# A change to a kernel

A Trainium2 kernel in raw Bass. Each change is traced through the code before it is run; then its result is given, and at the end why.

## The inputs

From the reference program:

~~~python
kernel_name = 'mk_gps_d2_gnn_r8_052da7'
~~~

The reference program's inputs, by name, type and shape:

~~~text
x: float32 [6250, 256]
src: int32 [200000]
dst: int32 [200000]
edge_type_8: int32 [200000]
L0_gnn_Wp: float32 [256, 256]
L0_gnn_a_src: float32 [1, 8, 32]
L0_gnn_a_trg: float32 [1, 8, 32]
L0_gnn_Wskip: float32 [256, 256]
L0_gnn_bias: float32 [256]
L0_mix_Wq: float32 [256, 256]
L0_mix_Wk: float32 [256, 256]
L0_mix_Wv: float32 [256, 256]
L0_mix_Wm: float32 [256, 256]
L0_mix_W1: float32 [512, 512]
L0_mix_W2: float32 [512, 256]
L0_mix_g1: float32 [256]
L0_mix_b1: float32 [256]
L0_mix_g2: float32 [256]
L0_mix_b2: float32 [256]
L0_ffn_W_fx: float32 [256, 512]
L0_ffn_b_fx: float32 [512]
L0_ffn_W_x: float32 [256, 512]
L0_ffn_b_x: float32 [512]
L0_ffn_W_slice: float32 [64, 64]
L0_ffn_b_slice: float32 [64]
L0_ffn_W_q: float32 [64, 64]
L0_ffn_W_k: float32 [64, 64]
L0_ffn_W_v: float32 [64, 64]
L0_ffn_W_out: float32 [512, 256]
L0_ffn_b_out: float32 [256]
L0_ffn_temperature: float32 [1, 8, 1, 1]
L1_gnn_weight: float32 [8, 256, 256]
L1_gnn_bias: float32 [256]
L1_mix_Wqkv: float32 [768, 256]
L1_mix_bqkv: float32 [768]
L1_mix_Wproj: float32 [256, 256]
L1_mix_bproj: float32 [256]
L1_mix_temperature: float32 [1, 8, 1, 1]
L1_ffn_gate_w: float32 [256, 8]
L1_ffn_gate_b: float32 [8]
L1_ffn_W1: float32 [8, 256, 512]
L1_ffn_b1: float32 [8, 512]
L1_ffn_W2: float32 [8, 512, 256]
L1_ffn_b2: float32 [8, 256]
~~~

## The kernel

This version passes the check below. Parts that the changes do not touch are left out, as marked.

~~~python
import struct
from contextlib import ExitStack
import concourse.bass as bass
from concourse import mybir
ALU = mybir.AluOpType
ACT = mybir.ActivationFunctionType
AX = mybir.AxisListType
F32 = mybir.dt.float32
BF16 = mybir.dt.bfloat16
I32 = mybir.dt.int32
I16 = mybir.dt.int16
RMAX = bass.bass_isa.ReduceOp.max
N, C, E = 6250, 256, 200000
P = 125
NT = N // P
H, D = 8, 32
EC = E // P
LANES = 128
CH = (E + NT * (LANES - 1)) // LANES
G = 13
# ... lines 21 to 52 left out
def constants(nc, m):
    sb = m.sb
    m.ident = sb("ident", [128, 128], F32)
    m.ones = sb("ones", [128, 128], F32)
# ... lines 57 to 59 left out
    with m.block() as block:
        @block.gpsimd
        def _(pool):
            pool.memset(m.ident[:, :], 0.0).then_inc(m.s_const, 1)
            pool.memset(m.ones[:, :], 1.0).then_inc(m.s_const, 1)
            pool.memset(m.ones3[:, :], 1.0)
            pool.iota(m.count_p[:, :], [[1, P]], base=0, channel_multiplier=0,
                      allow_small_or_imprecise_dtypes=True)
            pool.wait_ge(m.s_const, 2)
            pool.affine_select(out=m.ident[:, :], in_=m.ident[:, :], compare_op=ALU.not_equal, fill=1.0,
                               base=0, pattern=[[-1, 128]], channel_multiplier=1)
# ... lines 71 to 124 left out
def sort_constants(nc, m, hold):
    m.spare_no = hold("spare_no", [128, NT, 2], I32)
    m.spare_node = hold("spare_node", [128, NT, 2], I32)
    p_i = hold("p_i", [128, 1], I32)
    bit = hold("bit", [128, 8], I32)
    sign = hold("sign", [128, 8], F32)
    s_iota = m.sem("s_sort_iota")
    with m.block() as block:
        @block.gpsimd
        def _(pool):
            pool.iota(p_i[:, :], [[0, 1]], base=0, channel_multiplier=1).then_inc(s_iota, 1)
            pool.iota(m.spare_no[:, :, :], [[0, NT], [128, 2]], base=0, channel_multiplier=1).then_inc(s_iota, 1)
            pool.iota(m.spare_node[:, :, :], [[128, NT], [0, 2]], base=NOBODY, channel_multiplier=0).then_inc(s_iota, 1)
# ... lines 138 to 155 left out
def sorts_and_rows(nc, m, a, row_i, node_f):
    with ExitStack() as ctx:
        sb, ps, sem = m.scope(nc, ctx)
        bits = lambda x: x.bitcast(I32)
# ... lines 160 to 167 left out
        s_fill, s_node_t, s_src = sem("se_s_fill"), sem("se_s_node_t"), sem("se_s_src")
# ... lines 169 to 190 left out
        key_a, key_b, key_c, tile_i = (pb(x, [P, EC], I32) for x in ("key_a", "key_b", "key_c", "tile_i"))
# ... lines 192 to 196 left out
        need = pb("need", [128, NT], I32)
        live = pb("live", [128, NT, 2], I32)
        spare = pb("spare", [128, NT, 2], I32)
        prep.close()
        early = ExitStack()
        eb = lambda name, shape: early.enter_context(nc.sbuf_tensor(name, shape, F32))
        prod = eb("prod", [128, 2, 2, C])
        xn = [eb(f"xn{u}", [P, C]) for u in range(2)]
# ... lines 205 to 247 left out
        with m.block() as block:
            @block.sync
            def _(sp):
                def sort_work():
                    sp.dma_start(key_a[:, :], a["src"].rearrange("(p j) -> p j", p=P)).then_inc(s_load, 16)
                    sp.dma_start(key_b[:, :], a["dst"].rearrange("(p j) -> p j", p=P)).then_inc(s_load, 16)
                    sp.dma_start(key_c[:, :], a["edge_type_8"].rearrange("(p j) -> p j", p=P)).then_inc(s_load, 16)
                    sp.dma_start(w_ps[:, :, 0:C], a["L0_gnn_Wp"].rearrange("(c p) n -> p c n", p=128)).then_inc(s_wp, 16)
                    sp.dma_start(w_ps[:, :, C:2 * C], a["L0_gnn_Wskip"].rearrange("(c p) n -> p c n", p=128)).then_inc(s_wp, 16)
                    sp.dma_start(w_kv[:, :, 0:C], a["L0_mix_Wk"].rearrange("(c p) n -> p c n", p=128)).then_inc(s_wp, 16)
                    sp.dma_start(w_kv[:, :, C:2 * C], a["L0_mix_Wv"].rearrange("(c p) n -> p c n", p=128)).then_inc(s_wp, 16)
                    sp.dma_start(a_row[:, 0, :], a["L0_gnn_a_src"].rearrange("a h f -> a (h f)").broadcast_to((128, C))).then_inc(s_wp, 16)
                    sp.dma_start(a_row[:, 1, :], a["L0_gnn_a_trg"].rearrange("a h f -> a (h f)").broadcast_to((128, C))).then_inc(s_wp, 16)
                    sp.dma_start(skip_b[:, :], a["L0_gnn_bias"].rearrange("(o c) -> o c", o=1)).then_inc(s_wp, 16)
                    sp.dma_start(w_q[:, :, :], a["L0_mix_Wq"].rearrange("(c p) n -> p c n", p=128)).then_inc(s_wq, 16)
                    sp.dma_start(w_m[:, :, :], a["L0_mix_Wm"].rearrange("(c p) n -> p c n", p=128)).then_inc(s_wq, 16)
                    sp.wait_ge(s_prep, 1)
                    sp.dma_start(key_c[:, :], a["dst"].rearrange("(p j) -> p j", p=P)).then_inc(s_load, 16)
                    sp.dma_start(key_b[:, :], a["src"].rearrange("(p j) -> p j", p=P)).then_inc(s_load, 16)
                    sp.dma_start(m.x[:, :, :], a["x"].rearrange("(t p) c -> p t c", p=P)).then_inc(s_x, 16)
                    for k in range(2 * COUNTED):
# ... lines 269 to 276 stand in the diff
                    sp.wait_ge(s_zero, 3)
                    sp.dma_start(m.table0[N:N + 1, :], pad_row[:, :]).then_inc(s_pad, 16)
                    sp.dma_start(w1[:, :, :], a["L0_mix_W1"].rearrange("(c p) n -> p c n", p=128)).then_inc(s_w1, 16)
                    sp.dma_start(w2[:, :, :], a["L0_mix_W2"].rearrange("(c p) n -> p c n", p=128)).then_inc(s_w1, 16)
                    for c in range(2):
                        sp.dma_start(gb[:, 0, c:c + 1], a["L0_mix_g1"][128 * c:128 * c + 128].rearrange("(p o) -> p o", o=1)).then_inc(s_w1, 16)
                        sp.dma_start(gb[:, 1, c:c + 1], a["L0_mix_b1"][128 * c:128 * c + 128].rearrange("(p o) -> p o", o=1)).then_inc(s_w1, 16)
                    sp.dma_start(gb2[:, 0, :], a["L0_mix_g2"].rearrange("(o c) -> o c", o=1).broadcast_to((P, C))).then_inc(s_w1, 16)
                    sp.dma_start(gb2[:, 1, :], a["L0_mix_b2"].rearrange("(o c) -> o c", o=1).broadcast_to((P, C))).then_inc(s_w1, 16)
                    for k in range(6):
                        yield
                    for n in range(NT):
                        yield
                        sp.wait_ge(s_act, n + 1)
                        sp.wait_ge(s_sc, n + 1)
                        sp.dma_start(m.table0[n * P:n * P + P, :], row[n % 2][:, :]).then_inc(s_out[n % 2], 16)
                        sp.dma_start(m.skip_rows[n * P:n * P + P, :], skip[n % 2][:, :]).then_inc(s_out[n % 2], 16)
                        yield
                    yield
                    sp.wait_ge(s_out[0], 16 * NT)
                    sp.wait_ge(s_out[1], 16 * NT)
                    sp.wait_ge(s_pad, 16)
                    yield
                weave(plan, sort=sort_work(), rows=row_work())
# ... lines 301 to 307 stand in the diff
                    dve.memset(pick[:, :, :], 0.0)
                    dve.drain()
                    dve.memset(pick[:, :, :].rearrange("p a b -> p (a b)")[:, 0:NT * NT:NT + 1], 1.0)
                    for s in range(2):
                        key, packed, shift, null_row = ((key_a, [key_b, key_c], 16, 0), (key_c, [key_b], 13, N))[s]
                        x = keys[2 * s]
                        dve.memset(x[:, :], struct.unpack("f", struct.pack("I", KEY_BIT | (NOWHERE << shift) | null_row))[0])
                        if s == 0:
                            dve.memset(row_i[:, CH:CH + G], 0)
                        dve.wait_ge(s_load, 48 + 32 * s)
                        dve.tensor_scalar(tile_i[:, :], key[:, :], -float(P // 2), 1.0 / P, ALU.add, ALU.mult)
                        dve.drain()
                        dve.tensor_copy(tile16[:, :], tile_i[:, :])
                        dve.scalar_tensor_tensor(out=key[:, :], in0=tile_i[:, :], scalar=float(128 - P), in1=key[:, :],
                                                 op0=ALU.mult, op1=ALU.add)
                        yield
                        if s == 0:
                            dve.scalar_tensor_tensor(out=packed[0][:, :], in0=packed[0][:, :], scalar=float(R),
# ... lines 326 to 341 left out
                        dve.tensor_scalar(wide[:, :], m.ones[0:NT, 0:128], count[:, 0:1], None, ALU.mult).then_inc(s_wide, 1)
# ... lines 343 to 348 left out
                        dve.tensor_scalar(need[:, :], need[:, :], LANES - 1, None, ALU.bitwise_and)
                        dve.drain()
                        dve.tensor_scalar(need[:, :], need[:, :], -1.0, float(LANES), ALU.mult, ALU.add)
                        dve.drain()
                        dve.tensor_scalar(need[:, :], need[:, :], LANES - 1, None, ALU.bitwise_and)
                        dve.drain()
                        dve.tensor_tensor(live[:, :, :], m.spare_no[:, :, :],
                                          need[:, :].unsqueeze(2).broadcast_to((128, NT, 2)), ALU.is_lt)
# ... lines 357 to 367 left out
                    for s in range(1):
# ... lines 369 to 444 left out
                        for h in range(2):
                            dve.tensor_scalar(bits(low), bits(buf[at][:, half * h:half * h + half]), shift, LANES - 1,
# ... lines 447 to 458 left out
                        dve.tensor_scalar(bits(buf[at][:, 0:CH]), bits(k[:, 0:CH]), shift, LANES - 1,
# ... lines 460 to 473 left out
                def row_work():
# ... lines 475 to 542 left out
                    for slot in range(-LEAD, SPAN * PAIRS + TAIL):
# ... lines 544 to 548 left out
                        if i is not None:
# ... lines 550 to 556 left out
                            for j, p_m in enumerate((p_a, p_kv)):
                                for g in range(2):
                                    ins = dve.tensor_tensor(
                                        mn[:, j, 128 * g:128 * g + 128].rearrange("p (h v) -> p h v", h=4),
                                        p_m[0:P, 132 * g:132 * g + 128].rearrange("p (h v) -> p h v", h=4),
                                        z[:, j, g, :].unsqueeze(2).broadcast_to((P, 4, 32)), ALU.mult)
# ... lines 563 to 576 left out
                        if i is not None:
# ... lines 578 to 580 left out
                            dve.tensor_tensor(hn[:, :, :], hn[:, :, :], gb2[:, 0, :].unsqueeze(1).broadcast_to((P, 2, C)),
                                              ALU.mult)
                            dve.tensor_tensor(m.x[:, 2 * i:2 * i + 2, :], m.x[:, 2 * i:2 * i + 2, :],
                                              gb2[:, 1, :].unsqueeze(1).broadcast_to((P, 2, C)), ALU.add)
# ... lines 585 to 602 left out
            def _(act):
# ... lines 604 to 627 left out
                def row_work():
# ... lines 629 to 635 left out
                    act.activation(xn[0][:, :], m.x[:, 0, :], ACT.Identity, scale=m.rstd[:, 0:1], bias=m.nmr[:, 0:1]
                                   ).then_inc(s_xn, 1)
                    yield
                    for n in range(NT):
# ... lines 640 to 642 left out
                        if n + 1 < NT:
                            act.activation(xn[1 - u][:, :], m.x[:, n + 1, :], ACT.Identity, scale=m.rstd[:, n + 1:n + 2],
# ... lines 645 to 722 left out
            def _(pe):
# ... lines 724 to 766 left out
                def row_work():
# ... lines 768 to 780 left out
                    for n in range(NT):
# ... lines 782 to 784 left out
                        for c in range(2):
                            mm = pe.transpose(p_t[:, c * P:c * P + P], xn[n % 2][:, c * 128:c * 128 + 128], m.ident[0:P, 0:P])
# ... lines 787 to 801 left out
                        pe.matmul(p_a[0:P, C:2 * C], m.ones[0:1, 0:P], skip_b[:, :], start=False, stop=False)
# ... lines 803 to 928 left out
def score_bounds(nc, m, acc, smax):
    with ExitStack() as ctx:
        sb, ps, sem = m.scope(nc, ctx)
# ... lines 932 to 936 left out
        with m.block() as block:
            @block.vector
            def _(dve):
# ... lines 940 to 952 left out
                dve.tensor_tensor(bound, m.score[:, :, H:2 * H], top[:, :].unsqueeze(1).broadcast_to((P, NT, H)), ALU.add)
# ... lines 954 to 973 left out
def attend(nc, m, row_i, node_f, acc, smax):
    with ExitStack() as ctx:
        sb, ps, sem = m.scope(nc, ctx)
# ... lines 977 to 997 left out
        with m.block() as block:
            @block.gpsimd
            def _(pool):
                pool.iota(minus_p[:, :], [[0, 1]], base=0, channel_multiplier=-1,
                          allow_small_or_imprecise_dtypes=True).then_inc(s_p, 1)
                for n in range(NG):
                    for q, gs in parts:
                        if n >= 3:
                            pool.wait_ge(s_agg, (n - 3) * G + gs[-1] + 1)
                        for g in gs:
                            pool.indirect_dma_start(out=rows[n % 3][:, g, :], out_offset=None, in_=m.table0,
                                                    in_offset=bass.IndirectOffsetOnAxis(ap=row_i[:, n * G + g:n * G + g + 1],
# ... lines 1010 to 1023 left out
            def _(act):
# ... lines 1025 to 1027 left out
                def one_hot_turned(n):
# ... lines 1029 to 1031 left out
                    act.activation(hot_t[:, :, :].rearrange("p g e -> p (g e)"), wide[n % 2][:, :], ACT.Relu, bias=m.ones[0:P, 0:1],
# ... lines 1033 to 1055 left out
            def _(dve):
                def one_hot(n, v, gs):
                    k = len(gs)
                    dve.tensor_tensor(hot[v][:, gs[0]:gs[0] + k, :], m.count_p[:, :].unsqueeze(1).broadcast_to((128, k, P)),
                                      node_f[:, bass.ds(n * G + gs[0], k)].unsqueeze(2).broadcast_to((128, k, P)),
# ... lines 1061 to 1088 left out
                def step(n, w, lap):
# ... lines 1090 to 1107 left out
                    def scale_rows(q):
                        gs = parts[q][1]
                        part = rows[v][:, gs[0]:gs[-1] + 1, :]
                        dve.tensor_tensor(part[:, :, 0:C].rearrange("p g (h f) -> p g h f", h=H),
                                          part[:, :, 0:C].rearrange("p g (h f) -> p g h f", h=H),
                                          part[:, :, C:TW].unsqueeze(3).broadcast_to((128, len(gs), H, D)),
# ... lines 1114 to 1162 left out
        sb, ps, sem = m.scope(nc, ctx)
# ... lines 1164 to 1184 left out
def attention_add(nc, m, a, acc, z):
    with ExitStack() as ctx:
        sb, ps, sem = m.scope(nc, ctx)
# ... lines 1188 to 1192 left out
        with m.block() as block:
# ... lines 1194 to 1205 left out
            def _(dve):
                for n in range(NT + 2):
# ... lines 1208 to 1213 left out
                    if n < NT:
                        dve.tensor_tensor(y[u][:, :].rearrange("p (h f) -> p h f", h=H),
                                          acc[:, n, 0:C].rearrange("p (h f) -> p h f", h=H),
                                          z[:, n, :].unsqueeze(2).broadcast_to((P, H, D)), ALU.mult)
# ... lines 1218 to 1231 left out
def slice_logits_weights(nc, m, a, w_log, b_log):
    with ExitStack() as ctx:
        sb, ps, sem = m.scope(nc, ctx)
# ... lines 1235 to 1248 left out
        with m.block() as block:
# ... lines 1250 to 1259 left out
            def _(dve):
# ... lines 1261 to 1265 left out
                dve.tensor_copy(b_x[:, :, :], b_x1[:, :].unsqueeze(2).broadcast_to((128, 4, 3)))
# ... lines 1267 to 1271 left out
                for c in range(2):
                    dve.tensor_tensor(w_log[:, c, :].rearrange("p (h g) -> p h g", h=H),
                                      p_w[c][:, :].rearrange("p (h g) -> p h g", h=H),
                                      temp[:, :].unsqueeze(2).broadcast_to((128, H, SL)), ALU.mult)
                b = b_all[:, :].rearrange("p (h g) -> p h g", h=H)
                dve.tensor_tensor(b, p_b[0:3, :].rearrange("p (h g) -> p h g", h=H),
                                  b_s[:, :].unsqueeze(1).broadcast_to((3, H, SL)), ALU.add)
                dve.drain()
                dve.tensor_tensor(b, b, temp[0:3, :].unsqueeze(2).broadcast_to((3, H, SL)), ALU.mult)
# ... lines 1281 to 1297 left out
def slice_weights(nc, m, w_log, b_log, swt, sx):
    with ExitStack() as ctx:
        sb, ps, sem = m.scope(nc, ctx)
        xn = [sb(f"sl_xn{u}", [P, C + 1], F32) for u in range(2)]
# ... lines 1302 to 1312 left out
        with m.block() as block:
            @block.scalar
            def _(act):
                act.wait_ge(s_zero, 1)
                def front(n, u):
                    if later(n):
                        act.wait_ge(s_sum, n - 1)
                    act.activation(xn[u][:, 0:C], m.x[:, n, :], ACT.Identity, scale=m.rstd[:, bass.ds(n, 1)],
# ... lines 1321 to 1333 left out
            def _(dve):
                for u in range(2):
                    dve.memset(xn[u][:, C:C + 1], 1.0)
                dve.memset(zero[:, :], 0.0)
                dve.drain().then_inc(s_zero, 1)
                def step(n, u):
# ... lines 1340 to 1346 left out
                    dve.tensor_tensor(e, l, top[:, :].unsqueeze(2).broadcast_to((P, H, SL)), ALU.subtract).then_inc(s_sub, 1)
# ... lines 1348 to 1352 left out
                    dve.tensor_tensor(e, e, total[:, :].unsqueeze(2).broadcast_to((P, H, SL)), ALU.mult).then_inc(s_sw, 1)
# ... lines 1354 to 1358 left out
            def _(pe):
# ... lines 1360 to 1362 left out
                def front(n, u):
# ... lines 1364 to 1366 left out
                    for c in range(2):
                        mm = pe.transpose(p_t[:, P * c:P * c + P], xn[u][:, 128 * c:128 * c + 128], m.ident[0:P, 0:P])
# ... lines 1369 to 1376 left out
                def step(n, u, last):
# ... lines 1378 to 1385 left out
                    for o in range(4):
                        mm = pe.matmul(p_s[o][:, 0:C + 1], w[u][:, 128 * o:128 * o + 128], xn[u][:, :],
# ... lines 1388 to 1390 left out
def slice_attention(nc, m, a, sx, w_back):
    with ExitStack() as ctx:
        sb, ps, sem = m.scope(nc, ctx)
# ... lines 1394 to 1407 left out
        wide = lambda x: x.unsqueeze(2).broadcast_to((64, H, 64))
        with m.block() as block:
# ... lines 1410 to 1418 left out
            def _(pe):
# ... lines 1420 to 1433 left out
                for h in range(H):
                    mm = pe.matmul(b[4][0:64, h:h + 1], norm[0:1, 64 * h:64 * h + 64], m.ones[0:1, 0:1], start=True, stop=True)
# ... lines 1436 to 1513 left out
        sb, ps, sem = m.scope(nc, ctx)
# ... lines 1515 to 1554 left out
def relation_table(nc, m, w, row_i, node_f):
    with ExitStack() as ctx:
        sb, ps, sem = m.scope(nc, ctx)
        bits = lambda x: x.bitcast(I32)
        Q = FS // 4
        xn = [sb(f"rt_xn{u}", [P, C], F32) for u in range(2)]
# ... lines 1561 to 1572 left out
        with m.block() as block:
# ... lines 1574 to 1583 left out
            def _(act):
                def norm(n):
                    if n >= 2:
                        act.wait_ge(s_tr, n - 1)
                    act.activation(xn[n % 2][:, :], m.x[:, n, :], ACT.Identity, scale=m.rstd[:, n:n + 1],
# ... lines 1589 to 1630 left out
            def _(dve):
                def sort_work():
# ... lines 1633 to 1674 left out
                    dve.tensor_scalar(bits(lane[:, 0:CH]), bits(k[:, 0:CH]), 16, LANES - 1,
# ... lines 1676 to 1685 left out
            def _(pe):
                def turn(n):
# ... lines 1688 to 1690 left out
                    for c in range(2):
                        mm = pe.transpose(p_t[n % 2][:, P * c:P * c + P], xn[n % 2][:, 128 * c:128 * c + 128], m.ident[0:P, 0:P])
# ... lines 1693 to 1761 left out
def relational_mix(nc, m, a, row_i, node_f, acc):
    with ExitStack() as ctx:
        sb, ps, sem = m.scope(nc, ctx)
# ... lines 1765 to 1772 left out
        xn = sb("mo_xn", [P, C], F32)
        xt = sb("mo_xt", [128, 2, P], F32)
        sq = xn
# ... lines 1776 to 1813 left out
        with nc.Block() as block:
            @block.gpsimd
            def _(pool):
                for i in range(CH // 2):
                    if i >= RING:
                        pool.wait_ge(s_agg, i - RING + 1)
                    for j in range(2):
                        pool.indirect_dma_start(out=rows[:, i % RING, j, :], out_offset=None, in_=m.table1,
                                                in_offset=bass.IndirectOffsetOnAxis(ap=row_i[:, 2 * i + j:2 * i + j + 1], axis=0)
# ... lines 1823 to 1836 left out
            def _(act):
                def row_work():
                    for f in MIX_FRAMES:
                        k, q = f + 1, f - QUAD_AT + 2
                        n, e = f - QUAD_AT, f - QUAD_AT - 1
                        for t in range(SLOTS):
                            if k < NT:
                                if t == 1:
# ... lines 1845 to 1847 left out
                                    act.activation(xn[:, :], m.x[:, k, :], ACT.Identity, scale=m.rstd[:, k:k + 1],
# ... lines 1849 to 1867 left out
                            if 0 <= q < NT:
                                if t == 2:
# ... lines 1870 to 1875 left out
                                    act.activation(xn[:, :], m.x[:, q, :], ACT.Identity, scale=m.rstd[:, q:q + 1],
# ... lines 1877 to 1899 left out
            def _(dve):
# ... lines 1901 to 1910 left out
                def unit_rows(at, u, rows_at, s_read):
                    full = at.unsqueeze(2).broadcast_to((P, H, D))
                    half = at.unsqueeze(2).broadcast_to((P, H, D // 2))
# ... lines 1914 to 1923 left out
                def row_work():
                    for f in MIX_FRAMES:
                        k, i, q = f + 1, f - QUAD_AT + 1, f - QUAD_AT + 2
                        e = f - QUAD_AT - 1
                        for t in range(SLOTS):
# ... lines 1929 to 1972 left out
                            if 0 <= e < NT and t == 1:
# ... lines 1974 to 1979 left out
                                dve.tensor_tensor(heads(y[:, :]), v[:, :, 1:HB], z[:, :].unsqueeze(2).broadcast_to((P, H, D)),
# ... lines 1981 to 2003 left out
                def one_hot(n):
                    dve.tensor_tensor(hot[n % 2][:, :, :], m.count_p[:, :].unsqueeze(1).broadcast_to((128, HOTS, P)),
                                      node_f[:, n * HOTS:n * HOTS + HOTS].unsqueeze(2).broadcast_to((128, HOTS, P)),
# ... lines 2007 to 2030 left out
                dve.tensor_copy(acc[:, :, :], y[:, :].unsqueeze(1).broadcast_to((P, NT, C)))
# ... lines 2032 to 2037 left out
            def _(pe):
# ... lines 2039 to 2042 left out
                def fold_rest(n, g, what):
                    u = n % 2
                    half = v1[u][:, 4 * g:4 * g + 4, :].rearrange("p h v -> p (h v)")
                    if what == 2:
                        return add(p_one(g), m.ones[0:P, 0:3], half)
# ... lines 2048 to 2067 left out
                def row_work():
                    for f in MIX_FRAMES:
                        k, q = f + 1, f - QUAD_AT + 2
                        o, n, e = f - 1, f - QUAD_AT, f - QUAD_AT - 1
                        for t in range(SLOTS):
                            if k < NT:
                                if t == 7:
# ... lines 2075 to 2077 left out
                                    for c in range(2):
                                        mm = pe.transpose(p_t[:, P * c:P * c + P], xn[:, 128 * c:128 * c + 128], m.ident[0:P, 0:P])
# ... lines 2080 to 2105 left out
                            if 0 <= q < NT:
                                if t == 9:
# ... lines 2108 to 2112 left out
                                    for c in range(2):
                                        mm = pe.transpose(p_t[:, P * c:P * c + P], xn[:, 128 * c:128 * c + 128], m.ident[0:P, 0:P])
# ... lines 2115 to 2189 left out
NE = 8
GT = 10
MC = (2 * N + NE * (LANES - 1)) // LANES
MG = 15
RX, RY, LA = 8, 6, 5
BIAS_AT = RX + RY
HID_AT = BIAS_AT + 2 * NE
BACK_AT = HID_AT + 4
RING_G = (NT - BACK_AT) // 2
def experts(nc, m, a, out):
    with ExitStack() as ctx:
        sb, ps, sem = m.scope(nc, ctx)
        w1 = sb("ex_w1", [128, 2, NE, FH], F32)
        w2 = sb("ex_w2", [128, NE, 4, C], F32)
        b2 = sb("ex_b2", [128, NE, C], F32)
        w_g = sb("ex_w_g", [128, 2, NE], F32)
        b_g = sb("ex_b_g", [P, NE], F32)
        space = sb("ex_space", [128, NT, C], F32)
        xn = space[0:P, :, :]
# ... lines 2209 to 2215 stand in the diff
        col = sb("ex_col", [P, NT], F32)
        over = sb("ex_over", [P, GT, NE, NE], F32)
        same = sb("ex_same", [P, GT, NE, NE], F32)
        before = sb("ex_before", [P, NE, NE], F32)
        tri_f = sb("ex_tri_f", [P, P], F32)
        tri = sb("ex_tri", [P, P], BF16)
        full = sb("ex_full", [P, P], BF16)
        sel = sb("ex_sel", [P, NT, NE], BF16)
        run = [sb(f"ex_run{u}", [P, NT, NE], F32) for u in range(2)]
        pos = sb("ex_pos", [P, NT, NE], F32)
# ... lines 2226 to 2232 stand in the diff
        xtc = [sb(f"ex_xtc{u}", [128, 2, LANES], F32) for u in range(2)]
        ht_both = sb("ex_ht", [128, 2, 4, LANES], F32)
        ht = [ht_both[:, u, :, :] for u in range(2)]
        chunk_ge = ht_both[0:1, :, :, :].rearrange("p u q n -> p (u q n)")[:, 0:MC * NE].rearrange("p (c e) -> p c e", e=NE)
        p_t = [ps(f"ex_p_t{k}", [128, 512]) for k in range(2)]
        p_g = [ps(f"ex_p_g{k}", [128, 512]) for k in range(2)]
        p_h = [ps(f"ex_p_h{k}", [128, 512]) for k in range(2)]
        p_y = [ps(f"ex_p_y{k}", [128, 512]) for k in range(2)]
        p_pre, p_tot = p_h
        p_u = p_g
        s_g, s_w, s_tri, s_xn, s_tr, s_xt, s_gate, s_logit, s_sub, s_exp, s_sel, s_pre, s_place, s_scat = (
            sem("ex_" + x) for x in ("s_g", "s_w", "s_tri", "s_xn", "s_tr", "s_xt", "s_gate", "s_logit", "s_sub", "s_exp",
# ... lines 2245 to 2250 stand in the diff
        pairs = NT // 2
        def experts_of(engine, g):
            return nc.values_load_multi_w_load_instructions(
                chunk_e[0:1, MG * g:MG * g + MG], engines=[engine], min_val=0, max_val=NE - 1,
                skip_runtime_bounds_check_because="the number of an expert is a count from 0, made at most NE - 1")[1]
        with m.block() as block:
            @block.sync
            def _(sp):
                sp.dma_start(w_g[:, :, :], a["L1_ffn_gate_w"].rearrange("(c p) e -> p c e", p=128)).then_inc(s_g, 16)
                sp.dma_start(b_g[:, :], a["L1_ffn_gate_b"].rearrange("(o e) -> o e", o=1).broadcast_to((P, NE))).then_inc(s_g, 16)
                for c in range(2):
                    sp.dma_start(w1[:, c, :, :], a["L1_ffn_W1"][:, 128 * c:128 * c + 128, :].rearrange("e p n -> p e n")).then_inc(s_w, 16)
                for k in range(4):
                    sp.dma_start(w2[:, :, k, :], a["L1_ffn_W2"][:, 128 * k:128 * k + 128, :].rearrange("e p n -> p e n")).then_inc(s_w, 16)
                sp.dma_start(b2[:, :, :], a["L1_ffn_b2"].rearrange("(o e) c -> o e c", o=1).broadcast_to((128, NE, C))).then_inc(s_w, 16)
                sp.wait_ge(s_scat, 32 * NT)
                sp.dma_start(b1, a["L1_ffn_b1"].rearrange("(o e) n -> o e n", o=1).broadcast_to((128, NE, FH))).then_inc(s_b1, 16)
                for c in range(MC + LA):
                    if c < MC:
                        if c >= RX:
                            sp.wait_ge(s_tc, c - RX + 1)
                        sp.dma_start(xs[:, c % RX, :], m.moe_in[LANES * c:LANES * c + LANES, :]).then_inc(s_xs[c % RX], 16)
                    if c >= LA:
                        k = c - LA
                        sp.wait_ge(s_ys, k + 1)
                        sp.dma_start(m.moe_out[LANES * k:LANES * k + LANES, :], ys[:, k % RY, :]).then_inc(s_st[k % RY], 16)
                for k in range(NT // 5):
                    sp.wait_ge(s_fin, 5 * k + 5)
                    sp.dma_start(out.rearrange("(t p) c -> p t c", p=P)[:, 5 * k:5 * k + 5, :],
                                 m.x[:, 5 * k:5 * k + 5, :]).then_inc(s_out, 16)
                sp.wait_ge(s_out, 16 * (NT // 5))
            @block.scalar
            def _(act):
                def exps(g):
                    act.wait_ge(s_sub, g + 1)
                    act.activation(prob[:, GT * g:GT * g + GT, :], prob[:, GT * g:GT * g + GT, :], ACT.Exp).then_inc(s_exp, 1)
# ... lines 2287 to 2292 stand in the diff
                    if i >= 7 and (i - 7) % 5 == 0:
                        exps((i - 7) // 5)
                exps(NT // GT - 1)
                for c in range(-2, MC - 1):
                    if c + 1 >= 0:
                        act.wait_ge(s_u, c + 2)
                        if c >= 1:
                            act.wait_ge(s_y, c)
                        act.copy(ht[(c + 1) % 2].rearrange("p q n -> p (q n)"), p_u[(c + 1) % 2][:, :]).then_inc(s_ht, 1)
                    if c + 2 < MC:
                        act.wait_ge(s_hid, c + 3)
                        act.activation(hid[c % 2], hid[c % 2], ACT.Gelu).then_inc(s_gelu, 1)
            @block.gpsimd
            def _(pool):
                pool.affine_select(out=before[:, :, :], in_=m.ones[0:P, 0:NE * NE].rearrange("p (e j) -> p e j", e=NE),
                                   compare_op=ALU.is_gt, fill=0.0, base=0, pattern=[[1, NE], [-1, NE]],
# ... lines 2309 to 2320 stand in the diff
                    r = n % RING_G
                    if n >= RING_G:
                        pool.wait_ge(s_fin, n - RING_G + 1)
                    for k in range(2):
                        pool.indirect_dma_start(out=back[:, r, k, :], out_offset=None, in_=m.moe_out,
                                                in_offset=bass.IndirectOffsetOnAxis(ap=place[:, k, n:n + 1], axis=0)
                                                ).then_inc(s_back[r], 16)
            @block.vector
            def _(dve):
                def logits(g):
                    part, c = prob[:, GT * g:GT * g + GT, :], col[:, GT * g:GT * g + GT]
                    dve.wait_ge(s_gate, 5 * g + 5)
                    dve.tensor_tensor(part, p_g[g % 2][0:P, 0:GT * NE].rearrange("p (t e) -> p t e", e=NE),
                                      b_g[:, :].unsqueeze(1).broadcast_to((P, GT, NE)), ALU.add).then_inc(s_logit, 1)
                    dve.drain()
                    dve.tensor_reduce(c, part, AX.X, ALU.max)
                    dve.drain()
                    dve.tensor_tensor(part, part, c.unsqueeze(2).broadcast_to((P, GT, NE)), ALU.subtract).then_inc(s_sub, 1)
                def ranks(g):
                    part, c = prob[:, GT * g:GT * g + GT, :], col[:, GT * g:GT * g + GT]
                    dve.wait_ge(s_exp, g + 1)
                    dve.tensor_reduce(c, part, AX.X, ALU.add)
                    dve.drain()
                    dve.reciprocal(c, c)
                    dve.drain()
                    dve.tensor_tensor(part, part, c.unsqueeze(2).broadcast_to((P, GT, NE)), ALU.mult)
                    dve.drain()
                    own = part.unsqueeze(3).broadcast_to((P, GT, NE, NE))
                    other = part.unsqueeze(2).broadcast_to((P, GT, NE, NE))
                    dve.tensor_tensor(same[:, :, :, :], other, own, ALU.is_equal)
                    dve.tensor_tensor(over[:, :, :, :], other, own, ALU.is_gt)
                    dve.drain()
                    dve.tensor_tensor(same[:, :, :, :], same[:, :, :, :],
                                      before[:, :, :].unsqueeze(1).broadcast_to((P, GT, NE, NE)), ALU.mult)
                    dve.drain()
# ... lines 2356 to 2362 stand in the diff
                for i in range(pairs):
                    dve.wait_ge(s_tr, i + 1)
                    if i >= 2:
                        dve.wait_ge(s_gate, i - 1)
                    dve.tensor_copy(xt[i % 2][:, :, :].rearrange("p c n -> p (c n)"), p_t[i % 2][:, 0:4 * P]).then_inc(s_xt, 1)
                    if i >= 5 and i % 5 == 0:
                        logits(i // 5 - 1)
                    if i >= 7 and (i - 7) % 5 == 0:
                        ranks((i - 7) // 5)
                logits(NT // GT - 1)
                ranks(NT // GT - 1)
                dve.drain()
                dve.tensor_scalar(sel[:, :, :], rank[:, :, :], 2.0, None, ALU.is_lt).then_inc(s_sel, 1)
                dve.wait_ge(s_pre, 1)
                tot = p_tot[0:P, 0:NT * NE].rearrange("p (t e) -> p t e", e=NE)
                dve.tensor_copy(run[0][:, :, :], tot)
                dve.drain()
                at, k = 0, 1
# ... lines 2381 to 2385 left out
                dve.tensor_scalar(num_i[:, :], run[at][:, NT - 1, :], float(LANES - 1), None, ALU.add)
# ... lines 2387 to 2389 left out
                dve.tensor_tensor(pos[:, :, :], pos[:, :, :], p_pre[0:P, 0:NT * NE].rearrange("p (t e) -> p t e", e=NE), ALU.add)
                dve.drain()
                dve.tensor_copy(num[0][:, :], num_i[:, :])
                dve.drain()
                for s, k in enumerate((1, 2, 4)):
                    dve.tensor_tensor(num[(s + 1) % 2][:, k:NE], num[s % 2][:, k:NE], num[s % 2][:, 0:NE - k], ALU.add)
                    dve.tensor_copy(num[(s + 1) % 2][:, 0:k], num[s % 2][:, 0:k])
                    dve.drain()
                dve.tensor_tensor(base[:, :], num[1][:, :], num_i[:, :], ALU.subtract)
                dve.drain()
                dve.scalar_tensor_tensor(out=pos[:, :, :], in0=base[:, :].unsqueeze(1).broadcast_to((P, NT, NE)),
                                         scalar=float(LANES), in1=pos[:, :, :], op0=ALU.mult, op1=ALU.add)
                dve.drain()
                for k in range(2):
                    dve.scalar_tensor_tensor(out=run[k][:, :, :], in0=rank[:, :, :], scalar=float(k), in1=pos[:, :, :],
                                             op0=ALU.is_equal, op1=ALU.mult)
                dve.drain()
# ... lines 2407 to 2413 stand in the diff
                dve.tensor_reduce(chunk_f[:, :], chunk_ge[:, :, :], AX.X, ALU.add)
                dve.drain()
                dve.tensor_scalar(chunk_e[:, :], chunk_f[:, :], float(NE - 1), None, ALU.min).then_inc(s_place, 1)
                for k in range(2):
                    dve.scalar_tensor_tensor(out=run[k][:, :, :], in0=rank[:, :, :], scalar=float(k), in1=prob[:, :, :],
                                             op0=ALU.is_equal, op1=ALU.mult)
                dve.drain()
                for k in range(2):
                    dve.tensor_reduce(cw[:, k, :], run[k][:, :, :], AX.X, ALU.add)
                dve.wait_ge(s_w, 112)
                lists = {}
                def copy_turned(c):
                    dve.wait_ge(s_tc, c + 1)
                    if c >= 2:
                        dve.wait_ge(s_h, c - 1)
                    dve.tensor_copy(xtc[c % 2][:, :, :].rearrange("p c n -> p (c n)"), p_t[c % 2][:, 0:2 * LANES]).then_inc(s_xtc, 1)
                for c in range(-3, MC):
                    if 0 <= c + 2 < MC:
# ... lines 2432 to 2434 left out
                        dve.wait_ge(s_h, k + 1)
                        if k == 0:
                            dve.wait_ge(s_b1, 16)
                        if k >= 2:
                            dve.wait_ge(s_u, k - 1)
                        dve.tensor_tensor(hid[k % 2], p_h[k % 2][:, :],
                                          b1[:, bass.ds(lists[k // MG][k % MG], 1), :].rearrange("p o n -> p (o n)"),
                                          ALU.add).then_inc(s_hid, 1)
                    if c + 3 < MC:
                        copy_turned(c + 3)
                    if c >= 0:
                        dve.wait_ge(s_y, c + 1)
                        if c >= RY:
                            dve.wait_ge(s_st[c % RY], 16 * (c // RY))
                        dve.tensor_tensor(ys[:, c % RY, :], p_y[c % 2][:, 0:C],
                                          b2[:, bass.ds(lists[c // MG][c % MG], 1), :].rearrange("p o c -> p (o c)"),
                                          ALU.add).then_inc(s_ys, 1)
# ... lines 2452 to 2462 stand in the diff
                def gate(i):
                    pe.wait_ge(s_xt, i + 1)
                    g = i // 5
                    if g >= 2 and i % 5 == 0:
                        pe.wait_ge(s_logit, g - 1)
                    for j in range(2):
                        at = NE * (2 * (i % 5) + j)
                        for c in range(2):
                            mm = pe.matmul(p_g[g % 2][0:P, at:at + NE], xt[i % 2][:, c, P * j:P * j + P], w_g[:, c, :],
                                           start=c == 0, stop=c == 1)
                    mm.then_inc(s_gate, 1)
                for i in range(pairs):
                    pe.wait_ge(s_xn, i + 1)
                    if i >= 2:
                        pe.wait_ge(s_xt, i - 1)
                    for c in range(2):
                        for j in range(2):
                            at = (2 * c + j) * P
                            mm = pe.transpose(p_t[i % 2][:, at:at + P], xn[:, 2 * i + j, 128 * c:128 * c + 128], m.ident[0:P, 0:P])
# ... lines 2482 to 2489 left out
                def turn(c):
# ... lines 2491 to 2493 left out
                    for k in range(2):
                        mm = pe.transpose(p_t[c % 2][:, LANES * k:LANES * k + LANES], xs[:, c % RX, 128 * k:128 * k + 128],
# ... lines 2496 to 2505 left out
                def turn_hidden(c):
# ... lines 2507 to 2509 left out
                    for q in range(4):
                        mm = pe.transpose(p_u[c % 2][:, LANES * q:LANES * q + LANES], hid[c % 2][:, 128 * q:128 * q + 128],
# ... lines 2512 to 2522 left out
                pe.wait_ge(s_place, 2)
                lists = {}
                for c in range(-3, MC):
                    if 0 <= c + 2 < MC:
# ... lines 2527 to 2530 left out
                    if 0 <= c + 1 < MC:
                        turn_hidden(c + 1)
                    if c + 3 < MC:
# ... lines 2534 to 2536 left out
def program(nc, a, out):
    with ExitStack() as ctx:
        m = Shared()
        m.sb = lambda name, shape, dt: ctx.enter_context(nc.sbuf_tensor(name, shape, dt))
        m.sem = lambda name: ctx.enter_context(nc.semaphore(name))
# ... lines 2542 to 2544 left out
            m.blocks += 1
            return m.blocks
        m.next_block = next_block
        spent = []
        def phase_semaphore(name):
            spent.append(nc.alloc_semaphore(name))
            return spent[-1]
        def clear_semaphores():
            nc.all_engine_barrier()
            nc.clear_and_free_semaphores(spent)
            nc.all_engine_barrier()
            spent.clear()
        def scope(nc, inner):
            return (lambda name, shape, dt: inner.enter_context(nc.sbuf_tensor(name, shape, dt)),
                    lambda name, shape: inner.enter_context(nc.psum_tensor(name, shape, F32)),
                    phase_semaphore)
        m.scope = scope
        m.table0 = nc.dram_tensor("table0", (N + 1, TW), F32).ap()
# ... lines 2563 to 2570 stand in the diff
        m.rstd = m.sb("rstd", [P, NT], F32)
        m.nmr = m.sb("nmr", [P, NT], F32)
        m.tmp = m.sb("tmp", [P, NT * 8], F32)
        m.flip = m.sb("flip", [128, 9], F32)
        m.src_keys = nc.dram_tensor("src_keys", (128, FS), F32).ap()
        sorted_edges = ctx.enter_context(ExitStack())
        early = lambda name, shape, dt: sorted_edges.enter_context(nc.sbuf_tensor(name, shape, dt))
        m.score = early("score", [P, NT, 2 * H], F32)
        m.tile_dst = early("tile_dst", [1, CH], I16)
        sort_constants(nc, m, early)
        row_dst = early("row_dst", [LANES, CH + G], I32)
        node_dst = early("node_dst", [LANES, CH], BF16)
        sorts_and_rows(nc, m, a, row_dst, node_dst)
        clear_semaphores()
        with ExitStack() as attention:
            hold = lambda name, shape, dt: attention.enter_context(nc.sbuf_tensor(name, shape, dt))
            acc = hold("acc", [P, NT, TW], F32)
# ... lines 2588 to 2597 left out
        with ExitStack() as relational:
            hold = lambda name, shape, dt: relational.enter_context(nc.sbuf_tensor(name, shape, dt))
            m.tile_src = hold("tile_src", [1, CH], I16)
            row_src = hold("row_src", [LANES, CH + G], I32)
            node_src = hold("node_src", [LANES, CH], BF16)
# ... lines 2603 to 2646 left out
def kernel(**inputs):
# ... lines 2648 to 2653 left out
    for name in _INS:
# ... lines 2655 to 2657 left out
        aps[name] = nc.dram_tensor(f"in_{name}", v.shape, _mybir.dt.from_np(v.dtype), kind="ExternalInput").ap()
    out = nc.dram_tensor("out_x", (N, C), F32, kind="ExternalOutput").ap()
# ... lines 2660 to 2662 left out
~~~

## The check

Each version is built for the chip and then run in the instruction-level simulator with its race detector on. The run must end, and the outputs must be finite and agree with the reference within bounds. A version can fail by a data race, a semaphore race, a deadlock, NaN or inf, wrong values, a read of memory that it has not written, or a refusal by the build. The simulator fills memory that was never written with NaN and refuses most reads of bytes that still belong to an earlier tile.

## Change 1, to the kernel above

~~~diff
--- before.py
+++ after.py
@@ -269,8 +269,10 @@
                         yield
                     sp.wait_ge(s_src, 1)
                     sp.dma_start(m.src_keys, keys[0][:, :]).then_inc(s_kept, 16)
-                    sp.dma_start(m.moe_in.rearrange("(p a) (h c) -> p (a h) c", p=LANES, h=2),
+                    sp.dma_start(m.moe_in[0:MC * LANES, :].rearrange("(p a) (h c) -> p (a h) c", p=LANES, h=2),
                                  m.ones[:, :].unsqueeze(1).broadcast_to((128, 2 * MC, 128))).then_inc(s_fill, 16)
+                    sp.dma_start(m.moe_out[MC * LANES:, :].rearrange("(p a) (h c) -> p (a h) c", p=LANES, h=2),
+                                 m.ones[:, :].unsqueeze(1).broadcast_to((128, 6, 128))).then_inc(s_fill, 16)
                     for k in range(SORTED):
                         yield
                 def row_work():
@@ -301,7 +303,7 @@
                 sp.wait_ge(s_node_t, 1)
                 sp.dma_start(m.node_t.rearrange("(p e) -> p e", p=128), keys[0][:, FS // 2:FS].bitcast(BF16)).then_inc(s_fill, 16)
                 sp.wait_ge(s_kept, 16)
-                sp.wait_ge(s_fill, 32)
+                sp.wait_ge(s_fill, 48)
             @block.vector
             def _(dve):
                 def sort_work():
@@ -2209,7 +2211,7 @@
         xs, ys = space[:, 0:RX, :], space[:, RX:RX + RY, :]
         b1 = space[:, BIAS_AT:HID_AT, :].rearrange("p (e h) c -> p e (h c)", h=2)
         hid = [space[:, HID_AT + 2 * u:HID_AT + 2 * u + 2, :].rearrange("p h c -> p (h c)") for u in range(2)]
-        back = space[0:P, BACK_AT:BACK_AT + 2 * RING_G, :].rearrange("p (r k) c -> p r k c", k=2)
+        back = space[:, BACK_AT:BACK_AT + 2 * RING_G, :].rearrange("p (r k) c -> p r k c", k=2)
         xt = [sb(f"ex_xt{u}", [128, 2, 2 * P], F32) for u in range(2)]
         prob = sb("ex_prob", [P, NT, NE], F32)
         rank = sb("ex_rank", [P, NT, NE], F32)
@@ -2226,7 +2228,7 @@
         num = [sb(f"ex_num{u}", [P, NE], F32) for u in range(2)]
         num_i = sb("ex_num_i", [P, NE], I32)
         base = sb("ex_base", [P, NE], F32)
-        place = sb("ex_place", [P, 2, NT], I32)
+        place = sb("ex_place", [128, 2, NT], I32)
         cw = sb("ex_cw", [P, 2, NT], F32)
         chunk_f = sb("ex_chunk_f", [1, MC], F32)
         chunk_e = sb("ex_chunk_e", [1, MC], I16)
@@ -2245,6 +2247,7 @@
                                      "s_sel", "s_pre", "s_place", "s_scat"))
         s_b1, s_tc, s_xtc, s_h, s_hid, s_gelu, s_u, s_ht, s_y, s_ys, s_fin, s_out = (sem("ex_" + x) for x in (
             "s_b1", "s_tc", "s_xtc", "s_h", "s_hid", "s_gelu", "s_u", "s_ht", "s_y", "s_ys", "s_fin", "s_out"))
+        s_clear = sem("ex_s_clear")
         s_xs = [sem(f"ex_s_xs{r}") for r in range(RX)]
         s_st = [sem(f"ex_s_st{r}") for r in range(RY)]
         s_back = [sem(f"ex_s_back{r}") for r in range(RING_G)]
@@ -2287,6 +2290,8 @@
                 for i in range(pairs):
                     for j in range(2):
                         n = 2 * i + j
+                        if n % GT == 0:
+                            act.wait_ge(s_clear, n // GT + 1)
                         ins = act.activation(xn[:, n, :], m.x[:, n, :], ACT.Identity, scale=m.rstd[:, n:n + 1],
                                              bias=m.nmr[:, n:n + 1])
                     ins.then_inc(s_xn, 1)
@@ -2309,12 +2314,13 @@
                                    channel_multiplier=0).then_inc(s_tri, 1)
                 pool.affine_select(out=tri_f[:, :], in_=m.ones[0:P, 0:P], compare_op=ALU.is_gt, fill=0.0, base=0,
                                    pattern=[[1, P]], channel_multiplier=-1).then_inc(s_tri, 1)
+                pool.iota(place[:, :, :], [[3 * NT, 2], [3, NT]], base=MC * LANES - P, channel_multiplier=1).then_inc(s_tri, 1)
                 pool.wait_ge(s_xn, pairs)
                 pool.wait_ge(s_place, 1)
                 for n in range(NT):
                     for k in range(2):
                         pool.indirect_dma_start(out=m.moe_in, out_offset=bass.IndirectOffsetOnAxis(ap=place[:, k, n:n + 1], axis=0),
-                                                in_=xn[:, n, :], in_offset=None).then_inc(s_scat, 16)
+                                                in_=space[:, n, :], in_offset=None).then_inc(s_scat, 16)
                 for r in range(RY):
                     pool.wait_ge(s_st[r], 16 * ((MC - 1 - r) // RY + 1))
                 for n in range(NT):
@@ -2356,7 +2362,9 @@
                     dve.tensor_tensor(over[:, :, :, :], over[:, :, :, :], same[:, :, :, :], ALU.add)
                     dve.drain()
                     dve.tensor_reduce(rank[:, GT * g:GT * g + GT, :], over[:, :, :, :], AX.X, ALU.add)
-                dve.wait_ge(s_tri, 2)
+                for g in range(NT // GT):
+                    dve.memset(space[96:128, GT * g:GT * g + GT, :], 0.0).then_inc(s_clear, 1)
+                dve.wait_ge(s_tri, 3)
                 dve.wait_ge(s_g, 32)
                 dve.tensor_copy(tri[:, :], tri_f[:, :])
                 dve.memset(full[:, :], 1.0)
@@ -2407,7 +2415,7 @@
                 for k in range(2):
                     dve.tensor_reduce(cw[:, k, :], run[k][:, :, :], AX.X, ALU.add)
                 dve.drain()
-                dve.tensor_copy(place[:, :, :], cw[:, :, :]).then_inc(s_place, 1)
+                dve.tensor_copy(place[0:P, :, :], cw[:, :, :]).then_inc(s_place, 1)
                 dve.tensor_tensor(chunk_ge[:, :, :], m.count_p[0:1, 0:MC].unsqueeze(2).broadcast_to((1, MC, NE)),
                                   num[1][0:1, :].unsqueeze(1).broadcast_to((1, MC, NE)), ALU.is_ge)
                 dve.drain()
@@ -2452,11 +2460,11 @@
                 for n in range(NT):
                     r = n % RING_G
                     dve.wait_ge(s_back[r], 32 * (n // RING_G + 1))
-                    dve.scalar_tensor_tensor(out=back[:, r, 0, :], in0=back[:, r, 0, :], scalar=cw[:, 0, n:n + 1], in1=m.x[:, n, :],
+                    dve.scalar_tensor_tensor(out=back[0:P, r, 0, :], in0=back[0:P, r, 0, :], scalar=cw[:, 0, n:n + 1], in1=m.x[:, n, :],
                                              op0=ALU.mult, op1=ALU.add)
                     dve.drain()
-                    dve.scalar_tensor_tensor(out=m.x[:, n, :], in0=back[:, r, 1, :], scalar=cw[:, 1, n:n + 1],
-                                             in1=back[:, r, 0, :], op0=ALU.mult, op1=ALU.add).then_inc(s_fin, 1)
+                    dve.scalar_tensor_tensor(out=m.x[:, n, :], in0=back[0:P, r, 1, :], scalar=cw[:, 1, n:n + 1],
+                                             in1=back[0:P, r, 0, :], op0=ALU.mult, op1=ALU.add).then_inc(s_fin, 1)
             @block.tensor
             def _(pe):
                 pe.wait_ge(s_g, 32)
@@ -2563,8 +2571,8 @@
         m.skip_rows = nc.dram_tensor("skip_rows", (N, C), F32).ap()
         m.table1 = nc.dram_tensor("table1", (R * N, C), F32).ap()
         m.node_t = nc.dram_tensor("node_t", (FS * LANES,), BF16).ap()
-        m.moe_in = nc.dram_tensor("moe_in", (MC * LANES, C), F32).ap()
-        m.moe_out = nc.dram_tensor("moe_out", (MC * LANES, C), F32).ap()
+        m.moe_in = nc.dram_tensor("moe_in", ((MC + 3) * LANES, C), F32).ap()
+        m.moe_out = nc.dram_tensor("moe_out", ((MC + 3) * LANES, C), F32).ap()
         constants(nc, m)
         m.x = m.sb("x", [P, NT, C], F32)
         m.mean = m.sb("mean", [P, NT], F32)
~~~

### Trace

1. The hunks in order.
- `sorts_and_rows`, sync: the fill of `m.moe_in` is limited to rows `0:MC * LANES`. A second fill writes `m.moe_out[MC * LANES:, :]` from `m.ones` and adds 16 to `s_fill`.
- The last wait on `s_fill` goes from 32 to 48.
- `experts`: `back` spans all 128 partitions of `space`.
- `place` has 128 partitions.
- New semaphore `s_clear`.
- ACT waits on `s_clear` at each tenth tile.
- Pool: an `iota` into `place` increments `s_tri`, and the scatter source becomes `space[:, n, :]`.
- DVE: five memsets of `space[96:128, ...]`, and the `s_tri` wait goes from 2 to 3.
- DVE: the copy into `place` is cut to `0:P`.
- DVE: the final combines read `back[0:P, ...]`.
- `moe_in` and `moe_out` gain 3 * 128 rows.

2. Sizes. MC = (12500 + 8*127)//128 = 13516//128 = 105, so MC*LANES = 13440 and both DRAM tensors have 108*128 = 13824 rows. The first fill splits 13440 rows into p=128, a=105, and (a h) is 210 = 2*MC, matching the source. The second has 384 rows, a=3, (a h) = 6, matching `(128, 6, 128)`. Element counts are 384*256 = 98304 = 128*6*128. Each destination element is named once; only the source repeats, which a DMA may do.

3. Does the `s_fill` total reach 48? The printed increments are 16 for the moe_in fill, 16 for the moe_out fill and 16 for `m.node_t`. All come before `sp.wait_ge(s_fill, 48)` in sync order, and the sum is exactly 48. Since the wait asks for the full sum, the Trainium skill's warning in "DMA: Bandwidth & Descriptors" about a partial count met by another DMA's increments has no hold here. No other printed line waits on `s_fill`. `m.ones` comes from the earlier constants block and no printed line rewrites it.

4. What indices does the iota leave? The value is 13440 - 125 + p + 150k + 3n, with outer step `3 * NT` = 150 over k and inner step 3 over n. For p=125, k=0, n=0 it is 13440. For p=127, k=0, n=49 it is 13440+2+147 = 13589. For p=125, k=1, n=0 it is 13590. The last, p=127, k=1, n=49, is 13739, below 13824. Within one k, (p-125)+3n takes each of 0..149 once. All 300 rows are distinct, in one DMA and between DMAs, so overlapping unwaited scatters share no row. For p<125 the numbers would collide with real rows or with these spare rows, so it must be seen that they are replaced.

5. Replacement: `dve.tensor_copy(place[0:P, :, :], cw[:, :, :]).then_inc(s_place, 1)`. DVE earlier ran `dve.wait_ge(s_tri, 3)`. Increments on `s_tri` are the affine_select of `before`, that of `tri_f`, and the iota, three in all, with no other printed. Could the count be met before the iota finishes? It needs all three completions, so the iota's included. The copy over partitions 0..124 is therefore after the iota, and 125..127 keep their spare indices. Pool reads `place` after `pool.wait_ge(s_place, 1)`, whose increment lies behind that DVE wait. That also covers the caution in "GPSIMD Engine Reference" that consecutive Pool instructions do not order the cores: a semaphore path runs from the iota to the Pool read. The int32 output suits small integers, exact below 2^24. Shapes [125, 2, 50] agree.

6. The clear. The loop runs g=0..4 over tiles 10g..10g+9, partitions 96..127, each memset adding 1 to `s_clear`. It stands ahead of every DVE wait in this block, so nothing holds it back. ACT: n=0 waits for 1; i=5, j=0 gives n=10 and waits for 2; n=40 waits for 5. Only n%10==0 needs a wait because the memset covers ten tiles. ACT then writes 0..124, overlapping 96..124 after the zeros, so values survive. Could a later memset erase an activation? Memset g touches only tiles of its group, and ACT enters that group after its increment. One in-order engine makes all the increments, so thresholds 1..5 each name one memset. The sum is 5.

7. Does the new ACT wait close a cycle? DVE after the memsets waits for `s_tri` 3 (Pool, which has no wait before it) and `s_g` 32 (sync, first lines). None of these needs ACT. ACT needs only the memsets. `s_tr` then follows `s_xn` as before. No cycle.

8. Scatter source `space[:, n, :]`: 128 partitions against 128 indices. Partitions 125..127 were written by the memsets for all 50 tiles, zeros, so no NaN. Order: Pool waits `s_xn` for `pairs` = 25, whose last increment is behind ACT's wait `s_clear` >= 5. So both writers are ordered ahead of the DMA.

9. Reuse of those newly read bytes. Tiles 0..7 are `xs`, 8..13 `ys`, 14..29 `b1`, 30..33 `hid`, and 34..49 `back`, with RING_G = (50-34)//2 = 8. Sync loads `b1` and `xs` only after `sp.wait_ge(s_scat, 32 * NT)` = 1600, the complete total of 100 DMAs. `hid` is written after `s_h`, which depends on an `xs` load, and `ys` after `s_y`, similarly. `back` gathers start after all `s_st` waits, which lie behind `s_ys`. All writers of partitions 125..127 therefore come after the scatter has read them.

10. The gather: `back[:, r, k, :]` has 128 partitions. Partitions 125..127 read moe_out rows 13440..13739. Who writes those rows? The new fill, waited in sync before the sort block ends, with phase barriers such as `clear_semaphores()` between. Stores write only rows up to 13439. At n=0, Pool has waited every `s_st[r]` up to its last count: r=0 gives 16*(104//6+1) = 288, which is 18 stores, c=0,6,..,102. At n=8, slot 0 is reused after `s_fin` >= 1, and the DVE reached that after `s_back[0]` >= 32, so both earlier gathers had landed, the three extra partitions included. At n=49, r=1, the wait is `s_fin` >= 42, which covers n=41.

11. DVE combines: `back[0:P, r, 0, :]`, `m.x[:, n, :]` and `cw[:, 0, n:n+1]` all have 125 partitions starting at 0, so the operands agree and start in one quadrant. The ones in 125..127 of `back` are never read. The spare rows of `moe_in` are never loaded, because `xs` stops at row LANES*104+127 = 13439.

12. Legality and space. The memset starts at partition 96, a quadrant boundary, with 32 partitions in SBUF; DVE may write it. `place` keeps 400 bytes per partition, and the rest of SBUF does not grow. One semaphore is added: this phase has 14+12+1+6+6+8 = 47; the program total is not printed. Whether left-out code names `moe_in` cannot be seen.

13. Weighing: the riskiest new access is the scatter's read of `space` and `place` in partitions 125..127. It is closed by `act.wait_ge(s_clear, n // GT + 1)` through `pool.wait_ge(s_xn, pairs)`, and by `dve.wait_ge(s_tri, 3)` ahead of the `s_place` increment. The gather's spare rows are closed by `sp.wait_ge(s_fill, 48)`. No fault was found on any path, so the forecast is that the version will pass, the remainder resting on unseen lines.

Verdict before the run: it passes the check (chance of passing: 90 in 100).

### Result

The version passed the check. It also gave the right result on a Trainium2 chip.

## Why change 1 passed

A near version read memory that it had not written, or went out of bounds:

~~~text
RuntimeError: Attempt to read data for sbuf tensor ex_space (id: 195) accessed memory that's potentially conflicting with
  - ag_rows (line 2559, 
~~~

From that version to this one (the hunks that bear on the fault; 4 others are left out):

~~~diff
--- before.py
+++ after.py
@@ -2246,4 +2248,5 @@
         s_b1, s_tc, s_xtc, s_h, s_hid, s_gelu, s_u, s_ht, s_y, s_ys, s_fin, s_out = (sem("ex_" + x) for x in (
             "s_b1", "s_tc", "s_xtc", "s_h", "s_hid", "s_gelu", "s_u", "s_ht", "s_y", "s_ys", "s_fin", "s_out"))
+        s_clear = sem("ex_s_clear")
         s_xs = [sem(f"ex_s_xs{r}") for r in range(RX)]
         s_st = [sem(f"ex_s_st{r}") for r in range(RY)]
@@ -2288,4 +2291,6 @@
                     for j in range(2):
                         n = 2 * i + j
+                        if n % GT == 0:
+                            act.wait_ge(s_clear, n // GT + 1)
                         ins = act.activation(xn[:, n, :], m.x[:, n, :], ACT.Identity, scale=m.rstd[:, n:n + 1],
                                              bias=m.nmr[:, n:n + 1])
@@ -2358,4 +2363,6 @@
                     dve.drain()
                     dve.tensor_reduce(rank[:, GT * g:GT * g + GT, :], over[:, :, :, :], AX.X, ALU.add)
+                for g in range(NT // GT):
+                    dve.memset(space[96:128, GT * g:GT * g + GT, :], 0.0).then_inc(s_clear, 1)
                 dve.wait_ge(s_tri, 3)
                 dve.wait_ge(s_g, 32)
~~~

The easiest place to break is the widened scatter, whose source is now `in_=space[:, n, :]` over 128 partitions. The activations write only `xn`, which is `space[0:P, :, :]` with P = 125, so partitions 125 to 127 need another writer.

In the passing version that writer is `dve.memset(space[96:128, GT * g:GT * g + GT, :], 0.0).then_inc(s_clear, 1)`, for g = 0 to 4. It covers all 50 tiles. It also overlaps partitions 96 to 124, which ACT fills, so ACT takes `act.wait_ge(s_clear, n // GT + 1)` at n = 0, 10, 20, 30 and 40. Pool scatters only after `pool.wait_ge(s_xn, pairs)`, 25 increments, the last of which lies behind the fifth memset.

The near version has no memset, no `s_clear` and no ACT wait. Its scatter line is not printed, but it already waits for `s_tri` 3, so the `iota` for the added partitions, and most likely the wide source, are there. Its message says a read of `ex_space` touched memory "potentially conflicting with" `ag_rows`, an earlier tensor. The message as printed names no instruction; the read is likely the first scatter, in partitions 125 to 127. The deciding rule comes from the check: most reads of bytes that still belong to an earlier tile are refused. The memset makes those bytes belong to `ex_space`. The chip run of the passing version was right; the near version on a chip is not run.

The trace in hindsight. Steps 6 and 8 decided it: every tile of partitions 125 to 127 is zeroed, and the chain `s_clear`, `s_xn`, scatter orders both writers before the read. Step 8 argued from NaN ("zeros, so no NaN"). The near version's message shows the check meeting the missing write as bytes of an earlier tensor, which the same memset closes.

Step 12 is false in "14+12+1+6+6+8 = 47": `RX, RY, LA = 8, 6, 5` gives 8 `s_xs` semaphores, so the sum is 14+12+1+8+6+8 = 49.

Step 12 left two things to unprinted lines: the program's semaphore total and other uses of `moe_in`. The pass settles both for this build. No second fault was named.

To carry over. When a DMA's SBUF source is widened from 125 to 128 partitions, find the writer of the added partitions in every tile, and check that the padding write is ordered before any real write it overlaps and before the DMA.
